# A change to a kernel

A Trainium2 kernel in raw Bass. Each change is traced through the code before it is run; then its result is given, and at the end why.

## The inputs

From the reference program:

~~~python
kernel_name = 'mk_conv_preact_d4_conv_nchw256_r2_007c32'
~~~

The reference program's inputs, by name, type and shape:

~~~text
x: float32 [2, 128, 48, 48]
L0_conv_pw_w: float32 [128, 128]
L0_conv_off_w: float32 [18, 128]
L0_conv_off_b: float32 [18]
L0_conv_dw_w: float32 [128, 3, 3]
L1_conv_w1: float32 [32, 128]
L1_conv_b1: float32 [32]
L1_conv_gamma: float32 [32]
L1_conv_beta: float32 [32]
L1_conv_w2: float32 [6272, 32]
L1_conv_b2: float32 [6272]
L2_conv_w_om: float32 [27, 128, 3, 3]
L2_conv_b_om: float32 [27]
L2_conv_w_dc: float32 [128, 128, 3, 3]
L2_conv_b_dc: float32 [128]
L3_conv_Wq: float32 [128, 128]
L3_conv_Wk: float32 [128, 128]
L3_conv_Wv: float32 [128, 128]
L3_conv_Wo: float32 [128, 128]
~~~

## The kernel

This version passes the check below. Parts that the changes do not touch are left out, as marked.

~~~python
from contextlib import ExitStack
import numpy as np
import concourse.bass as bass
from concourse import mybir
F32 = mybir.dt.float32
BF16 = mybir.dt.bfloat16
I32 = mybir.dt.int32
ALU = mybir.AluOpType
ACT = mybir.ActivationFunctionType
AX = mybir.AxisListType
B, C, H, W = 2, 128, 48, 48
S = H * W
N = B * S
GROUP = 4
ROWS = 8
CH = ROWS * W
NCH = S // CH
BANK = 512
K2 = 9
PW = 50
# ... lines 21 to 30 left out
RO = 32
# ... lines 32 to 39 left out
RP = 3 * RED
WQ = 4
HEADS, HD = 8, 16
NH = B * HEADS
KT = S // 128
QC = CH
# ... lines 46 to 57 stand in the diff
    def link(self, ins):
        self.count += 1
        ins.then_inc(self.sem, 1)
        self.eng.wait_ge(self.sem, self.base + self.count)
def semaphores(ctx, nc, prefix, names):
    return {n: ctx.enter_context(nc.semaphore(f"{prefix}_{n}")) for n in names.split()}
GN_SEMS = "stats means var std norm gchain "
def norm_vector(nc, dve, s, t, write, stats=None, loaded=None):
    chain = Chain(dve, s["gchain"])
# ... lines 67 to 75 left out
        last = nc.vector.bn_aggr(t["mv"][:, b, :], t["bst"][:, b, 0:stats, :].rearrange("p q e -> p (q e)"))
    chain.link(last)
    chain.link(nc.vector.tensor_tensor(t["msq"][:, :], t["mv"][:, :, 0], t["mv"][:, :, 0], ALU.mult))
    nc.vector.tensor_tensor(t["mv"][:, :, 1], t["mv"][:, :, 1], t["msq"][:, :], ALU.add).then_inc(s["stats"], 1)
# ... lines 80 to 89 left out
    nc.tensor.matmul(t["ps"][:, 0, 0:2 * B], t["gavg"][:, :], t["mv"][:, :, :].rearrange("p b e -> p (b e)"),
                     start=True, stop=True).then_inc(s["means"], 1)
# ... lines 92 to 94 left out
def window(img, b, r, ky, kx):
    at = (ROWS * r + ky) * PW + kx
# ... lines 97 to 100 left out
def sampling_layer(nc, g, modulated):
    TURNS = B * TILES // SLOTS
    with ExitStack() as ctx:
        def sb(name, shape, dt=F32):
            return ctx.enter_context(nc.sbuf_tensor(f"l{2 * modulated}_{name}", shape, dt))
        s = semaphores(ctx, nc, f"l{2 * modulated}", SAMPLE_SEMS)
        t = g
        ps = g["ps"]
# ... lines 109 to 127 left out
        else:
            wk = sb("wk", [128, K2, 128])
            offw, offb = g["off_w"], g["off_b"]
            xg = sb("xg", [128, N])
# ... lines 132 to 136 left out
        with nc.Block() as block:
# ... lines 138 to 146 left out
                        pool.sem_inc(s["passed"], 1)
# ... lines 148 to 252 left out
            def _(dve):
# ... lines 254 to 305 left out
                def sum_corners(turn, slot):
                    i = turn * SLOTS + slot
                    for gr in range(GROUPS):
                        dve.wait_ge(s["first_corner"], GROUPS * i + (gr + 1))
                        for j in range(1, 4):
                            for k in range(gr * GK, (gr + 1) * GK):
                                last = nc.vector.scalar_tensor_tensor(
# ... lines 313 to 408 left out
def involution_layer(nc, g):
    with ExitStack() as ctx:
        def sb(name, shape, dt=F32):
            return ctx.enter_context(nc.sbuf_tensor(f"l1_{name}", shape, dt))
        s = semaphores(ctx, nc, "l1", INV_SEMS)
        ps = g["ps"]
        xg = sb("xg", [128, N])
# ... lines 416 to 424 left out
        first = sb("first", [RP, 2, CH], BF16)
# ... lines 426 to 429 left out
        RING = K7
        ACC = 7
        PAIRS = B * NCH // 2
        TP, RW = 2 * TAPS, 2 * K7
# ... lines 434 to 449 left out
        with nc.Block() as block:
# ... lines 451 to 508 left out
            def _(dve):
# ... lines 510 to 541 left out
                def into_x(c):
                    xt = g["x"][:, bass.ds(c * CH, CH)]
                    nc.vector.tensor_tensor(xt, ps[:, ACC, 0:CH], xt, ALU.add).then_inc(s["added"], 1)
                STEPS = {2: (take_rest, 0), 5: (third_part, 0), 8: (take_rest, 1), 11: (third_part, 1)}
                def rows(pair, b, r2, first=False, last=False):
                    for row in range(RW):
                        half, ky = divmod(row, K7)
                        if row in STEPS and not last:
                            step, h = STEPS[row]
                            step(pair * 2 + (2 + h), h)
                        for kx in range(K7):
                            if kx == kind(row - 2)[2][0]:
                                dve.wait_ge(s["acc_mm"], pair * RW + (row + 1))
                            elif kx in ADDS_READING and not (first and row < 2):
                                dve.wait_ge(s["psum"], pair * pool_adds(RW) + (pool_adds(row - 2) + ADDS_READING[kx]))
                            dve.wait_ge(s["wgt_mm"], pair * TP + (row * K7 + kx + 1))
                            src = flat[:, bass.ds(b * IN + r2 * (2 * ROWS * IW) + (half * ROWS + ky) * IW,
                                                  ROWS * IW)] \
                                .rearrange("p (r w) -> p r w", w=IW)[:, :, kx:kx + W]
                            nc.vector.tensor_tensor(
                                prod[:, row % 2, kx, :].rearrange("p (r w) -> p r w", w=W),
                                ps[:, kx, 0:CH].rearrange("p (r w) -> p r w", w=W), src, ALU.mult) \
                                .then_inc(s["products"], 1)
                        if kind(row)[1]:
                            dve.wait_ge(s["products"], pair * TP + (row * K7 + K7 - 1 + RING))
                            nc.vector.tensor_tensor(prod[:, row % 2, 5, :], prod[:, row % 2, 5, :],
                                                    prod[:, row % 2, 4, :], ALU.add).then_inc(s["dsum"], 1)
                        if row == 1 and not first:
                            dve.wait_ge(s["acc_mm"], pair * RW + 2)
                            into_x(pair * 2 - 1)
                        if row == K7 + 1:
                            dve.wait_ge(s["acc_mm"], pair * RW + (K7 + 2))
                            into_x(pair * 2)
# ... lines 575 to 584 left out
            def _(pe):
# ... lines 586 to 595 left out
                def weights(pair, row, kx):
                    tap, k = row * K7 + kx, row * K7 % TAPS + kx
                    at = bass.ds(pair * (2 * CH) + (row // K7) * CH, CH)
# ... lines 599 to 603 left out
                def add(pair, row):
                    pe.wait_ge(s["psum"], pair * pool_adds(RW) + pool_adds(row + 1))
                    pe.wait_ge(s["dsum"], pair * vector_adds(RW) + vector_adds(row + 1))
                    pe.wait_ge(s["products"], pair * TP + ((row + 1) * K7 + RING))
# ... lines 608 to 614 left out
                def rows(pair, first):
                    pe.wait_ge(s["prepared"], pair * 2 + 2)
                    for row in range(RW):
                        for kx in range(K7):
                            weights(pair, row, kx)
                            if kx == ADD_AT and not (first and row < 2):
                                add(pair, row - 2)
                rows(0, True)
                with pe.Fori(1, PAIRS) as pair:
# ... lines 624 to 632 stand in the diff
            return ctx.enter_context(nc.sbuf_tensor(f"l3_{name}", shape, dt))
        s = semaphores(ctx, nc, "l3", ATT_SEMS)
        ps = g["ps"]
        xg = sb("xg", [128, N])
        part = sb("part", [128, B, 2, 3, S], BF16)
        rest = sb("rest", [128, 2, CH])
        v_all = sb("v_all", [128, NH, KT, HD])
        v_s = sb("v_s", [128, 2, KT, 32])
# ... lines 641 to 679 stand in the diff
        with nc.Block() as block:
            @block.sync
            def _(sp):
                def store(b):
                    for side in range(2):
                        sp.wait_ge(s["split"], (2 * b + side + 1) * NCH)
                        for p in range(3):
# ... lines 687 to 724 stand in the diff
                    sp.dma_start(out[b, :, r * CH:(r + 1) * CH], g["x"][:, c * CH:(c + 1) * CH]).then_inc(s["saved"], 16)
                sp.wait_ge(s["saved"], 16 * B * NCH)
            @block.gpsimd
            def _(pool):
                chain = Chain(pool, s["pchain"])
                chain.link(nc.gpsimd.memset(v_s[:, :, :, HD:32], 0.0))
                chain.link(nc.gpsimd.memset(ks[KROWS:KROWS + MROWS, :, :], 1.0))
                chain.link(nc.gpsimd.memset(o_s[:, :], 1.0))
                chain.link(nc.gpsimd.tensor_copy(identb[:, :], g["ident"][:, :]))
                nc.gpsimd.memset(v_s[:, :, :, HD:HD + 1], 1.0).then_inc(s["const"], 1)
                for b in range(B):
                    for side in range(2):
                        for r in range(NCH):
                            n = (2 * b + side) * NCH + r
                            pool.wait_ge(s["part2"], 2 * n + 2)
# ... lines 740 to 790 stand in the diff
                norm_scalar(nc, act, s, g)
                for b in range(B):
                    for side in range(2):
                        for r in range(NCH):
                            n = (2 * b + side) * NCH + r
                            act.wait_ge(s["proj"], n + 1)
# ... lines 797 to 847 stand in the diff
                    return nc.vector.tensor_scalar(xg[:, b * S:(b + 1) * S], g["x"][:, b * S:(b + 1) * S],
                                                   mean, rstd, ALU.subtract, ALU.mult)
                norm_vector(nc, dve, s, g, write, stats=TILES)
                for b in range(B):
                    for side in range(2):
                        for r in range(NCH):
                            n = (2 * b + side) * NCH + r
                            p0, p1 = (part[:, b, side, i, r * CH:(r + 1) * CH] for i in range(2))
                            dve.wait_ge(s["part1"], n + 1)
                            if n >= 2:
                                dve.wait_ge(s["split"], n - 1)
                            nc.vector.scalar_tensor_tensor(rest[:, n % 2, :], ps[:, n % 2, 0:CH],
                                                           HD ** -0.5 if side == 0 else 1.0, p0,
# ... lines 861 to 925 stand in the diff
                norm_tensor(nc, pe, s, g)
                for b in range(B):
                    pe.wait_ge(s["norm"], b + 1)
                    for side in range(2):
                        for r in range(NCH):
                            n = (2 * b + side) * NCH + r
                            if n >= 2:
                                pe.wait_ge(s["part2"], 2 * n - 3)
                            nc.tensor.matmul(ps[:, n % 2, 0:CH], g["wqk"][:, side, :],
                                             xg[:, b * S + r * CH:b * S + (r + 1) * CH],
# ... lines 936 to 1063 stand in the diff
    ("w1", [128, RP]), ("b1", [RP, 1]), ("gamma", [RP, 1]), ("beta", [RP, 1]),
    ("w2", [WQ * RED, TAPS * C // WQ]), ("b2", [TAPS, C]),
    ("w_om", [128, K2, RO]), ("b_om", [OT * RO, 1]), ("w_dc", [128, K2, 128]), ("b_dc", [128, 1]),
    ("wqk", [128, 2, 128]), ("wv", [128, 128]), ("wo", [128, 128]),
]
FIRST = 7
def load_first(sp, g):
    for b in range(B):
        sp.dma_start(g["x"][:, b * S:(b + 1) * S], g["in_x"][b, :, :]).then_inc(g["x_loaded"][b], 16)
    for name, shape in CONSTS[:FIRST]:
        sp.dma_start(g[name][:], g["consts"][name]).then_inc(g["first_loaded"], 16)
def load_rest(sp, g):
    for name, shape in CONSTS[FIRST:]:
        sp.dma_start(g[name][:], g["consts"][name]).then_inc(g["rest_loaded"], 16)
def split_weights(nc, dve, g):
    dve.wait_ge(g["rest_loaded"], 16 * (len(CONSTS) - FIRST))
    chain = Chain(dve, g["split"])
# ... lines 1081 to 1108 left out
        g["ps"] = ctx.enter_context(nc.psum_tensor("ps", [128, 8, BANK], F32))
# ... lines 1110 to 1127 left out
def lay_out(i):
# ... lines 1129 to 1131 left out
    base = np.stack([pos[:, :, None] // W - 1 + tap // 3, pos[:, :, None] % W - 1 + tap % 3], -1)
# ... lines 1133 to 1169 left out
~~~

## The check

Each version is built for the chip and then run in the instruction-level simulator with its race detector on. The run must end, and the outputs must be finite and agree with the reference within bounds. A version can fail by a data race, a semaphore race, a deadlock, NaN or inf, wrong values, a read of memory that it has not written, or a refusal by the build. The simulator fills memory that was never written with NaN and refuses most reads of bytes that still belong to an earlier tile.

## Change 1, to the kernel above

~~~diff
--- before.py
+++ after.py
@@ -46,12 +46,23 @@
 NQC = S // QC
 CHUNKS = NH * NQC
 CT = 4
-AHEAD = CT + 1
+BATCHES = CHUNKS // CT
+V_TILES = N // 128
+WPB = KT // 2
+WINDOWS = BATCHES * WPB
+WPC = 9
+WIDES = 4
+ALL_WIDES = CHUNKS * WPC
+LEAD = (CT + 1) * WPC
+ROWS_WARM = (14, 23, 32, 41)
+ROWS_AT = (0, 3, 5, 7)
+TURN_AT = 2
+Z_AT = (0, 1, 2, 3, 4, 5, 6, 7)
+ST_RING, AB, AB_RING, AV = 3, 3, 2, 7
 Q_PARTS = (0, 0, 0, 1, 1, 2)
 K_PARTS = (0, 1, 2, 0, 1, 0)
 KROWS = len(Q_PARTS) * HD
 MROWS = 3
-ERING = 3
 class Chain:
     def __init__(self, eng, sem):
         self.eng, self.sem, self.count, self.base = eng, sem, 0, 0
@@ -624,9 +635,39 @@
                     rows(pair, False)
                 add(PAIRS, -2)
                 add(PAIRS, -1)
-ATT_SEMS = GN_SEMS + ("const proj part1 part2 split v_mm v_all stored kmax0 kmax1 key0 key1 query0 query1 query2 "
-                      "v_slot st_mm exp av_mm a_mm max negmax nsplit rows_mm rows o_sb ot_mm ochain out z_in "
-                      "zt_mm zt z_mm z_added saved pchain passed")
+ATT_SEMS = GN_SEMS + ("const proj part1 part2 split stored kmax0 kmax1 key0 key1 query0 query1 query2 "
+                      "v_slot st_full st_free ab_full ab_free av_mm negmax nsplit o_sb ochain out z_in "
+                      "z_added saved pchain")
+class Entries:
+    def __init__(self):
+        self.st, self.ab = {}, {}
+        for n in range(LEAD):
+            self.ab["max", n] = len(self.ab)
+            if n < V_TILES:
+                self.st["value", n] = len(self.st)
+            if n in ROWS_WARM:
+                self.st["rows", ROWS_WARM.index(n)] = len(self.st)
+        for w in range(WINDOWS):
+            gb, at = divmod(w, WPB)
+            if at == TURN_AT and gb:
+                self.ab["turn", gb - 1] = len(self.ab)
+            if gb == BATCHES - 1 and at in Z_AT:
+                self.st["z", Z_AT.index(at)] = len(self.st)
+            for j in range(WIDES):
+                if wide_of(w, j) < ALL_WIDES:
+                    self.ab["max", wide_of(w, j)] = len(self.ab)
+                for i in (2 * j, 2 * j + 1):
+                    self.st["score", w, i] = len(self.st)
+            if gb == BATCHES - 1 and at in Z_AT:
+                self.ab["z", Z_AT.index(at)] = len(self.ab)
+            if at in ROWS_AT and gb < BATCHES - 1:
+                self.st["rows", (gb + 1) * CT + ROWS_AT.index(at)] = len(self.st)
+        self.ab["turn", BATCHES - 1] = len(self.ab)
+        for c in range(len(Z_AT), B * NCH):
+            self.st["z", c] = len(self.st)
+            self.ab["z", c] = len(self.ab)
+def wide_of(w, j):
+    return LEAD + WIDES * w + j
 def attention_layer(nc, g, out):
     with ExitStack() as ctx:
         def sb(name, shape, dt=F32):
@@ -641,39 +682,42 @@
         qs = sb("qs", [KROWS + MROWS, 3, CT * QC], BF16)
         ks = sb("ks", [KROWS + MROWS, 2, S], BF16)
         ka = sb("ka", [KROWS, 2, S], BF16)
-        e = sb("e", [128, ERING, CT, QC])
-        mx = sb("mx", [128, 2, 3, NQC])
+        e = sb("e", [128, 2, 2 * CT, QC])
+        mx = sb("mx", [128, 2, 3, 3])
         nm = sb("nm", [128, 2, 3])
         nr = sb("nr", [128, 2, 3])
         nsp = sb("nsp", [128, 2, 3, MROWS], BF16)
         identb = sb("identb", [128, 128], BF16)
         o_s = sb("o_s", [128, QC])
         rec = sb("rec", [128, 3, CT])
-        o_t = sb("o_t", [128, CT + CHUNKS, 3, HD])
         z_in = sb("z_in", [128, 2, 3, C])
         z_t = sb("z_t", [128, 2, CH])
+        o_t = xg[:, :].rearrange("p (g i d) -> p g i d", i=3, d=HD)
         stack = nc.dram_tensor("qk_parts", [2 * 3 * B * 128, S], BF16).ap()
-        ST, AB, AV, MISC = 0, 3, 6, 7
-        RING = 3
         kmax = [s["kmax0"], s["kmax1"]]
         key = [s["key0"], s["key1"]]
         query = [s["query0"], s["query1"], s["query2"]]
         KEY_LOADS = 16 * len(K_PARTS)
-        PIECES = [[(0, 0, 0, CT * QC)],
-                  [(0, CT * QC, 0, S - CT * QC), (1, 0, S - CT * QC, 2 * CT * QC - S)],
-                  [(1, 2 * CT * QC - S, 0, CT * QC)]]
-        BATCHES = len(PIECES)
-        PAIRS = NH // 2
-        UNITS = CT * KT
-        V_TILES = N // 128
-        ROWS_AT = (1, 6, 10, 15)
-        TURN_AT = 3
-        Z_AT = {5 + 2 * c: c for c in range(NCH)}
-        def z_banks(c):
-            return (AB if c < NCH else ST + c % 2), AB + 1 + c % 2
+        no = Entries()
+        def pieces(gb):
+            at = 0
+            while at < CT * QC:
+                head, q0 = divmod(gb * CT * QC + at, S)
+                n = min(CT * QC - at, S - q0)
+                yield head, q0, at, n
+                at += n
+        QUERY_LOADS = [16 * len(Q_PARTS) * len(list(pieces(gb))) for gb in range(BATCHES)]
+        def query_total(gb):
+            return sum(QUERY_LOADS[gb % 3:gb + 1:3])
+        def last_batch(head):
+            return ((head + 1) * NQC - 1) // CT
+        def st_bank(n):
+            return n % ST_RING
+        def ab_bank(n):
+            return AB + 2 * (n % AB_RING)
         def gather_heads(engine, c):
             b, r = divmod(c, NCH)
-            g0 = CT + b * HEADS * NQC + r
+            g0 = b * HEADS * NQC + r
             return engine.tensor_copy(
                 z_in[:, c % 2, :, :].rearrange("p i (h d) -> p i h d", d=HD),
                 o_t[:, g0:g0 + (HEADS - 1) * NQC + 1:NQC, :, :].rearrange("p h i d -> p i h d"))
@@ -687,38 +731,38 @@
                             r0 = (side * 3 + p) * B * 128 + b * 128
                             sp.dma_start(stack[r0:r0 + 128, :], part[:, b, side, p, :]).then_inc(s["stored"], 16)
                     sp.wait_ge(s["stored"], 16 * 3 * 2 * (b + 1))
-                def keys(n, tile, slot, sem):
+                def keys(n, tile, sem):
                     for i, p in enumerate(K_PARTS):
-                        sp.dma_start(tile[HD * i:HD * (i + 1), slot, :],
-                                     stack[bass.ds(n * HD + (3 + p) * B * 128, HD), :]).then_inc(sem[slot], 16)
-                def queries(m, k):
-                    for head, q0, at, n in PIECES[k]:
+                        r0 = (3 + p) * B * 128 + n * HD
+                        sp.dma_start(tile[HD * i:HD * (i + 1), n % 2, :], stack[r0:r0 + HD, :]) \
+                            .then_inc(sem[n % 2], 16)
+                def queries(gb):
+                    for head, q0, at, n in pieces(gb):
                         for i, p in enumerate(Q_PARTS):
-                            sp.dma_start(qs[HD * i:HD * (i + 1), k, at:at + n],
-                                         stack[bass.ds(m * (2 * HD) + (head * HD + p * B * 128), HD), q0:q0 + n]) \
-                                .then_inc(query[k], 16)
+                            r0 = p * B * 128 + head * HD
+                            sp.dma_start(qs[HD * i:HD * (i + 1), gb % 3, at:at + n], stack[r0:r0 + HD, q0:q0 + n]) \
+                                .then_inc(query[gb % 3], 16)
                 store(0)
-                queries(0, 0)
-                keys(0, ka, 0, kmax)
-                queries(0, 1)
-                keys(0, ks, 0, key)
-                keys(1, ka, 1, kmax)
-                keys(1, ks, 1, key)
-                queries(0, 2)
+                queries(0)
+                keys(0, ka, kmax)
+                queries(1)
+                keys(0, ks, key)
+                keys(1, ka, kmax)
+                keys(1, ks, key)
+                queries(2)
                 store(1)
-                with sp.Fori(0, PAIRS - 1) as m:
-                    sp.wait_ge(s["a_mm"], m * (2 * NQC * KT) + NQC * KT)
-                    keys(m * 2 + 2, ka, 0, kmax)
-                    sp.wait_ge(s["st_mm"], m * (BATCHES * UNITS) + UNITS)
-                    queries(m + 1, 0)
-                    sp.wait_ge(s["a_mm"], m * (2 * NQC * KT) + 2 * NQC * KT)
-                    keys(m * 2 + 3, ka, 1, kmax)
-                    sp.wait_ge(s["st_mm"], m * (BATCHES * UNITS) + 2 * UNITS)
-                    keys(m * 2 + 2, ks, 0, key)
-                    queries(m + 1, 1)
-                    sp.wait_ge(s["st_mm"], m * (BATCHES * UNITS) + 3 * UNITS)
-                    queries(m + 1, 2)
-                    keys(m * 2 + 3, ks, 1, key)
+                for gb in range(BATCHES):
+                    for n in range(2, NH):
+                        if (NQC * (n - 1) * WPC - LEAD) // (WIDES * WPB) == gb - 1:
+                            sp.wait_ge(s["ab_full"], no.ab["max", NQC * (n - 1) * WPC - 1] + 1)
+                            keys(n, ka, kmax)
+                    if gb and gb + 2 < BATCHES:
+                        sp.wait_ge(s["st_full"], no.st["score", gb * WPB - 1, 2 * CT - 1] + 1)
+                        queries(gb + 2)
+                    for n in range(2, NH):
+                        if last_batch(n - 2) == gb - 1:
+                            sp.wait_ge(s["st_full"], no.st["score", gb * WPB - 1, 2 * CT - 1] + 1)
+                            keys(n, ks, key)
                 for c in range(B * NCH):
                     sp.wait_ge(s["z_added"], c + 1)
                     b, r = divmod(c, NCH)
@@ -740,51 +784,39 @@
                             nc.gpsimd.tensor_tensor(part[:, b, side, 2, r * CH:(r + 1) * CH], rest[:, n % 2, :],
                                                     part[:, b, side, 1, r * CH:(r + 1) * CH], ALU.subtract) \
                                 .then_inc(s["split"], 1)
-                def take_v(n, slot):
-                    nc.gpsimd.tensor_copy(
-                        v_s[:, slot, :, 0:HD],
-                        v_all[:, :, :, :].rearrange("p n t d -> p (n t d)")[:, bass.ds(n * (KT * HD), KT * HD)]
-                        .rearrange("p (t d) -> p t d", d=HD)).then_inc(s["v_slot"], 1)
-                def split_max(ga, slot):
+                pool.wait_ge(s["const"], 1)
+                def take_v(n):
+                    nc.gpsimd.tensor_copy(v_s[:, n % 2, :, 0:HD], v_all[:, n, :, :]).then_inc(s["v_slot"], 1)
+                def split_max(ga):
+                    slot = ga % 2
                     pool.wait_ge(s["negmax"], ga + 1)
-                    pool.sem_inc(s["passed"], 1)
+                    if ga >= 2:
+                        pool.wait_ge(s["st_full"], no.st["rows", ga - 2] + 1)
                     n1, n2, n3 = (nsp[:, slot, :, i] for i in range(3))
                     chain.link(nc.gpsimd.tensor_copy(n1, nm[:, slot, :]))
                     chain.link(nc.gpsimd.tensor_tensor(nr[:, slot, :], nm[:, slot, :], n1, ALU.subtract))
-                    pool.sem_inc(s["passed"], 1)
                     chain.link(nc.gpsimd.tensor_copy(n2, nr[:, slot, :]))
                     nc.gpsimd.tensor_tensor(n3, nr[:, slot, :], n2, ALU.subtract).then_inc(s["nsplit"], 1)
-                for ga in range(AHEAD):
-                    if ga >= 2:
-                        pool.wait_ge(s["rows_mm"], ga - 1)
-                    split_max(ga, ga % 2)
-                pool.wait_ge(s["v_all"], V_TILES)
-                pool.wait_ge(s["const"], 1)
-                pool.sem_inc(s["passed"], 1)
-                take_v(0, 0)
-                def pair(m, last):
-                    for k in range(BATCHES):
-                        if k == 0 or (k == 2 and not last):
-                            pool.wait_ge(s["av_mm"], m * (BATCHES * KT) + (k * KT + ERING))
-                            pool.sem_inc(s["passed"], 1)
-                            take_v(m * 2 + 1 + k // 2, 1 - k // 2)
-                        for i in range(CT):
-                            ahead = k * CT + i + AHEAD
-                            if not (last and ahead >= 2 * NQC):
-                                pool.wait_ge(s["rows_mm"], m * (2 * NQC) + (ahead - 1))
-                                split_max(m * (2 * NQC) + ahead, ahead % 2)
-                start = chain.count
-                with pool.Fori(0, PAIRS - 1) as m:
-                    chain.base = m * (3 * 2 * NQC)
-                    pair(m, False)
-                links = chain.count - start
-                assert links == 3 * 2 * NQC
-                chain.base, chain.count = 0, start + links * (PAIRS - 1)
-                pair(PAIRS - 1, True)
-                pool.wait_ge(s["out"], PAIRS * BATCHES // B + 2)
-                for c in range(NCH):
+                for ga in range(CT):
+                    split_max(ga)
+                pool.wait_ge(s["st_free"], no.st["value", V_TILES - 1] + 1)
+                take_v(0)
+                take_v(1)
+                split_max(CT)
+                for gb in range(BATCHES):
+                    for i in range(CT):
+                        ga = gb * CT + CT + 1 + i
+                        if ga < CHUNKS:
+                            split_max(ga)
+                        if i == 0:
+                            for n in range(2, NH):
+                                if last_batch(n - 2) == gb - 1:
+                                    pool.wait_ge(s["av_mm"], gb * WPB)
+                                    take_v(n)
+                pool.wait_ge(s["out"], BATCHES - 1)
+                for c in range(len(Z_AT)):
                     if c >= 2:
-                        pool.wait_ge(s["zt_mm"], c - 1)
+                        pool.wait_ge(s["st_full"], no.st["z", c - 2] + 1)
                     gather_heads(nc.gpsimd, c).then_inc(s["z_in"], 1)
             @block.scalar
             def _(act):
@@ -797,51 +829,54 @@
                             nc.scalar.activation(part[:, b, side, 0, r * CH:(r + 1) * CH], ps[:, n % 2, 0:CH],
                                                  ACT.Copy, scale=HD ** -0.5 if side == 0 else 1.0) \
                                 .then_inc(s["part1"], 1)
-                def take_values(n):
+                act.wait_ge(s["const"], 1)
+                def take_value(n):
                     b, t = divmod(n, TILES)
-                    act.wait_ge(s["v_mm"], n + 1)
+                    at = no.st["value", n]
+                    act.wait_ge(s["st_full"], at + 1)
                     nc.scalar.copy(v_all[:, b * HEADS:(b + 1) * HEADS, t, :],
-                                   ps[:, ST + n % 2, 0:128].rearrange("p (h d) -> p h d", d=HD)) \
-                        .then_inc(s["v_all"], 1)
-                act.wait_ge(s["const"], 1)
-                act.sem_inc(s["exp"], RING)
-                def exp(step, kt, i):
-                    slot = kt % ERING
-                    act.wait_ge(s["st_mm"], step * CT + (i + 1))
-                    act.wait_ge(s["av_mm"], step + 1)
-                    nc.scalar.activation(e[:, slot, i, :], ps[:, ST + (kt * CT + i) % RING, 0:QC], ACT.Exp).then_inc(s["exp"], 1)
-                def rows(gr, slot, i):
-                    act.wait_ge(s["rows_mm"], gr + 1)
-                    nc.scalar.copy(qs[KROWS:KROWS + MROWS, slot, i * QC:(i + 1) * QC],
-                                   ps[KROWS:KROWS + MROWS, MISC, 0:QC]).then_inc(s["rows"], 1)
-                for ga in range(AHEAD):
-                    for n in range(ga * KT // 2, min((ga + 1) * KT // 2, V_TILES)):
-                        take_values(n)
-                    if ga:
-                        rows(ga - 1, 0, ga - 1)
-                for i in range(CT):
-                    exp(0, 0, i)
-                def pair(m, last):
-                    for k in range(BATCHES):
-                        gb = m * BATCHES + k
-                        end = last and k == BATCHES - 1
-                        for kt in range(KT):
-                            if not (end and kt == KT - 1):
-                                for i in range(CT):
-                                    exp(gb * KT + (kt + 1), kt + 1, i)
-                            if kt in ROWS_AT and not end:
-                                i = ROWS_AT.index(kt)
-                                rows(gb * CT + (CT + i), (k + 1) % BATCHES, i)
-                        act.wait_ge(s["av_mm"], gb * KT + (KT + ERING))
-                        act.wait_ge(s["ot_mm"], gb + 1)
-                        nc.scalar.copy(o_s[:, :], ps[:, AV, 0:QC]).then_inc(s["o_sb"], 1)
-                with act.Fori(0, PAIRS - 1) as m:
-                    pair(m, False)
-                pair(PAIRS - 1, True)
-                for c in range(NCH, B * NCH):
-                    act.wait_ge(s["zt_mm"], c + 1)
-                    act.wait_ge(s["z_mm"], c - 1)
-                    nc.scalar.copy(z_t[:, c % 2, :], ps[:, z_banks(c)[0], 0:CH]).then_inc(s["zt"], 1)
+                                   ps[:, st_bank(at), 0:128].rearrange("p (h d) -> p h d", d=HD)) \
+                        .then_inc(s["st_free"], 1)
+                def exp(w, i):
+                    at = no.st["score", w, i]
+                    act.wait_ge(s["st_full"], at + 1)
+                    if w >= 2:
+                        act.wait_ge(s["av_mm"], w - 1)
+                    nc.scalar.activation(e[:, w % 2, i, :], ps[:, st_bank(at), 0:QC], ACT.Exp).then_inc(s["st_free"], 1)
+                def take_rows(ga):
+                    at = no.st["rows", ga]
+                    act.wait_ge(s["st_full"], at + 1)
+                    nc.scalar.copy(qs[KROWS:KROWS + MROWS, ga // CT % 3, ga % CT * QC:(ga % CT + 1) * QC],
+                                   ps[KROWS:KROWS + MROWS, st_bank(at), 0:QC]).then_inc(s["st_free"], 1)
+                def take_sums(gb):
+                    act.wait_ge(s["av_mm"], (gb + 1) * WPB)
+                    if gb:
+                        act.wait_ge(s["ab_full"], no.ab["turn", gb - 1] + 1)
+                    nc.scalar.copy(o_s[:, :], ps[:, AV, 0:QC]).then_inc(s["o_sb"], 1)
+                def take_z(c):
+                    at = no.st["z", c]
+                    act.wait_ge(s["st_full"], at + 1)
+                    if c >= 2:
+                        act.wait_ge(s["ab_full"], no.ab["z", c - 2] + 1)
+                    nc.scalar.copy(z_t[:, c % 2, :], ps[:, st_bank(at), 0:CH]).then_inc(s["st_free"], 1)
+                for n in range(LEAD):
+                    if n < V_TILES:
+                        take_value(n)
+                    if n in ROWS_WARM:
+                        take_rows(ROWS_WARM.index(n))
+                for w in range(WINDOWS):
+                    gb, at = divmod(w, WPB)
+                    if gb == BATCHES - 1 and at in Z_AT:
+                        take_z(Z_AT.index(at))
+                    for i in range(2 * CT):
+                        exp(w, i)
+                    if at == 0 and gb:
+                        take_sums(gb - 1)
+                    if at in ROWS_AT and gb < BATCHES - 1:
+                        take_rows((gb + 1) * CT + ROWS_AT.index(at))
+                take_sums(BATCHES - 1)
+                for c in range(len(Z_AT), B * NCH):
+                    take_z(c)
             @block.vector
             def _(dve):
                 def write(b, mean, rstd):
@@ -861,65 +896,52 @@
                                                            ALU.mult, ALU.subtract).then_inc(s["part2"], 1)
                             dve.wait_ge(s["part2"], 2 * n + 1)
                             nc.vector.tensor_copy(p1, rest[:, n % 2, :]).then_inc(s["part2"], 1)
-                dve.sem_inc(s["max"], RING)
-                def reduce(ga, slot, u):
-                    dve.wait_ge(s["a_mm"], ga * KT + (u + 1))
-                    nc.vector.tensor_reduce(mx[:, slot, u // NQC, u % NQC:u % NQC + 1],
-                                            ps[:, AB + u % RING, 0:CH], AX.X, ALU.max).then_inc(s["max"], 1)
-                    if u == KT - 1:
-                        dve.wait_ge(s["max"], ga * KT + (KT + RING))
-                        nc.vector.tensor_reduce(nm[:, slot, :], mx[:, slot, :, :], AX.X, ALU.max, negate=True) \
+                def reduce(n):
+                    ga, u = divmod(n, WPC)
+                    at = no.ab["max", n]
+                    if u == 0 and ga >= 2:
+                        dve.wait_ge(s["nsplit"], ga - 1)
+                    dve.wait_ge(s["ab_full"], at + 1)
+                    nc.vector.tensor_reduce(mx[:, ga % 2, u // 3, u % 3:u % 3 + 1],
+                                            ps[:, ab_bank(at):ab_bank(at) + 2, 0:CH], AX.XY, ALU.max) \
+                        .then_inc(s["ab_free"], 1)
+                    if u == WPC - 1:
+                        dve.wait_ge(s["ab_free"], at + 1)
+                        nc.vector.tensor_reduce(nm[:, ga % 2, :], mx[:, ga % 2, :, :], AX.X, ALU.max, negate=True) \
                             .then_inc(s["negmax"], 1)
-                for ga in range(AHEAD):
-                    if ga >= 2:
-                        dve.wait_ge(s["nsplit"], ga - 1)
-                    for u in range(KT):
-                        reduce(ga, ga % 2, u)
-                def normalise(at):
-                    dve.wait_ge(s["ot_mm"], at + 1)
-                    sums = ps[:, MISC, 0:3 * 128].rearrange("p (t i d) -> p t i d", t=3, d=32)
+                def normalise(gb):
+                    at = no.ab["turn", gb]
+                    dve.wait_ge(s["ab_full"], at + 1)
+                    sums = ps[:, ab_bank(at), 0:3 * 128].rearrange("p (t i d) -> p t i d", t=3, d=32)
                     nc.vector.reciprocal(rec[:, :, :], sums[:, :, :, HD]).then_inc(s["ochain"], 1)
-                    dve.wait_ge(s["ochain"], at + 1)
-                    size = CT * 3 * HD
+                    dve.wait_ge(s["ochain"], gb + 1)
                     nc.vector.tensor_tensor(
-                        o_t[:, :, :, :].rearrange("p g t d -> p (g t d)")[:, bass.ds(at * size, size)]
-                        .rearrange("p (i t d) -> p t i d", t=3, d=HD),
+                        o_t[:, gb * CT:(gb + 1) * CT, :, :].rearrange("p i t d -> p t i d"),
                         sums[:, :, :, 0:HD], rec[:, :, :].unsqueeze(3).to_broadcast([128, 3, CT, HD]), ALU.mult) \
-                        .then_inc(s["out"], 1)
-                def pair(m, last):
-                    for k in range(BATCHES):
-                        for kt in range(KT):
-                            for i in range(CT):
-                                ahead, u = divmod(k * UNITS + kt * CT + i, KT)
-                                ahead += AHEAD
-                                if not (last and ahead >= 2 * NQC):
-                                    if u == 2:
-                                        dve.wait_ge(s["nsplit"], m * (2 * NQC) + (ahead - 1))
-                                    reduce(m * (2 * NQC) + ahead, ahead % 2, u)
-                                if kt == TURN_AT + 1 and i == 0:
-                                    normalise(m * BATCHES + k)
-                            if last and k == BATCHES - 1:
-                                if kt in Z_AT:
-                                    c = Z_AT[kt]
-                                    dve.wait_ge(s["zt_mm"], c + 1)
-                                    nc.vector.tensor_copy(z_t[:, c % 2, :], ps[:, z_banks(c)[0], 0:CH]) \
-                                        .then_inc(s["zt"], 1)
-                                if kt - 1 in Z_AT:
-                                    add_z(Z_AT[kt - 1])
+                        .then_inc(s["ab_free"], 1)
                 def add_z(c):
-                    dve.wait_ge(s["z_mm"], c + 1)
+                    at = no.ab["z", c]
+                    dve.wait_ge(s["ab_full"], at + 1)
                     xt = g["x"][:, c * CH:(c + 1) * CH]
-                    nc.vector.tensor_tensor(xt, ps[:, z_banks(c)[1], 0:CH], xt, ALU.add).then_inc(s["z_added"], 1)
-                with dve.Fori(0, PAIRS - 1) as m:
-                    pair(m, False)
-                pair(PAIRS - 1, True)
-                normalise(PAIRS * BATCHES)
-                dve.wait_ge(s["out"], PAIRS * BATCHES + 2)
-                for c in range(NCH, B * NCH + 2):
+                    nc.vector.tensor_tensor(xt, ps[:, ab_bank(at), 0:CH], xt, ALU.add).then_inc(s["ab_free"], 1)
+                for n in range(LEAD):
+                    reduce(n)
+                for w in range(WINDOWS):
+                    gb, at = divmod(w, WPB)
+                    if at == TURN_AT and gb:
+                        normalise(gb - 1)
+                    for j in range(WIDES):
+                        if wide_of(w, j) < ALL_WIDES:
+                            reduce(wide_of(w, j))
+                    if gb == BATCHES - 1 and at in Z_AT:
+                        add_z(Z_AT.index(at))
+                normalise(BATCHES - 1)
+                dve.wait_ge(s["ab_free"], no.ab["turn", BATCHES - 1] + 1)
+                for c in range(len(Z_AT), B * NCH + 2):
                     if c < B * NCH:
-                        dve.wait_ge(s["zt_mm"], c - 1)
+                        dve.wait_ge(s["st_full"], no.st["z", c - 2] + 1)
                         gather_heads(nc.vector, c).then_inc(s["z_in"], 1)
-                    if c >= NCH + 2:
+                    if c >= len(Z_AT) + 2:
                         add_z(c - 2)
             @block.tensor
             def _(pe):
@@ -936,128 +958,116 @@
                                              start=True, stop=True).then_inc(s["proj"], 1)
                 pe.wait_ge(s["part2"], 2 * 2 * B * NCH)
                 pe.wait_ge(s["const"], 1)
-                pe.sem_inc(s["av_mm"], ERING)
-                def scores(m, step, chunk, kt):
-                    i = chunk % CT
-                    if chunk % NQC == 0 and kt == 0:
-                        pe.wait_ge(key[chunk // NQC % 2], m * KEY_LOADS + (chunk // NQC // 2 + 1) * KEY_LOADS)
-                    pe.wait_ge(s["exp"], step * CT + (i + 1))
-                    nc.tensor.matmul(ps[:, ST + (kt * CT + i) % RING, 0:QC], ks[:, chunk // NQC % 2, kt * 128:(kt + 1) * 128],
-                                     qs[:, chunk // CT % BATCHES, i * QC:(i + 1) * QC], start=True, stop=True) \
-                        .then_inc(s["st_mm"], 1)
-                def by_query(m, chunk, u):
-                    if chunk % CT == 0 and u == 0:
-                        turn, slot = divmod(chunk // CT, BATCHES)
-                        loads = 16 * len(Q_PARTS) * len(PIECES[slot])
-                        pe.wait_ge(query[slot], m * loads + (turn + 1) * loads)
-                    if chunk % NQC == 0 and u == 0:
-                        pe.wait_ge(kmax[chunk // NQC % 2], m * KEY_LOADS + (chunk // NQC // 2 + 1) * KEY_LOADS)
-                    pe.wait_ge(s["max"], m * (2 * NQC * KT) + (chunk * KT + u + 1))
-                    q0 = chunk % CT * QC + (u // NQC) * 128
-                    nc.tensor.matmul(ps[:, AB + u % RING, 0:CH], qs[0:KROWS, chunk // CT % BATCHES, q0:q0 + 128],
-                                     ka[:, chunk // NQC % 2, (u % NQC) * CH:(u % NQC + 1) * CH],
-                                     start=True, stop=True).then_inc(s["a_mm"], 1)
-                def rows(gr, slot):
-                    pe.wait_ge(s["nsplit"], gr + 1)
+                def enter_st(at):
+                    if at >= ST_RING:
+                        pe.wait_ge(s["st_free"], at - ST_RING + 1)
+                    return st_bank(at)
+                def enter_ab(at):
+                    if at >= AB_RING:
+                        pe.wait_ge(s["ab_free"], at - AB_RING + 1)
+                    return ab_bank(at)
+                def score(w, i):
+                    gb, at = divmod(w, WPB)
+                    kt, j = 2 * at + i // CT, i % CT
+                    head, first = divmod(gb * CT + j, NQC)
+                    if i < CT and at == 0 and (first == 0 or j == 0):
+                        pe.wait_ge(key[head % 2], (head // 2 + 1) * KEY_LOADS)
+                    if i == 0 and at == 0:
+                        pe.wait_ge(s["st_free"], no.st["rows", gb * CT + CT - 1] + 1)
+                    bank = enter_st(no.st["score", w, i])
+                    nc.tensor.matmul(ps[:, bank, 0:QC], ks[:, head % 2, kt * 128:(kt + 1) * 128],
+                                     qs[:, gb % 3, j * QC:(j + 1) * QC], start=True, stop=True) \
+                        .then_inc(s["st_full"], 1)
+                def by_query(n):
+                    ga, u = divmod(n, WPC)
+                    head = ga // NQC
+                    if u == 0 and ga % CT == 0:
+                        pe.wait_ge(query[ga // CT % 3], query_total(ga // CT))
+                    if u == 0 and ga % NQC == 0:
+                        pe.wait_ge(kmax[head % 2], (head // 2 + 1) * KEY_LOADS)
+                    bank = enter_ab(no.ab["max", n])
+                    q0 = ga % CT * QC + u // 3 * 128
+                    for h in range(2):
+                        k0 = (u % 3 * 2 + h) * CH
+                        last = nc.tensor.matmul(ps[:, bank + h, 0:CH], qs[0:KROWS, ga // CT % 3, q0:q0 + 128],
+                                                ka[:, head % 2, k0:k0 + CH], start=True, stop=True)
+                    last.then_inc(s["ab_full"], 1)
+                def rows(ga):
+                    pe.wait_ge(s["nsplit"], ga + 1)
+                    bank = enter_st(no.st["rows", ga])
                     for i in range(3):
-                        last = nc.tensor.matmul(ps[KROWS:KROWS + MROWS, MISC, i * 128:(i + 1) * 128],
-                                                nsp[:, slot, i, :], identb[:, :], start=True, stop=True,
+                        last = nc.tensor.matmul(ps[KROWS:KROWS + MROWS, bank, i * 128:(i + 1) * 128],
+                                                nsp[:, ga % 2, i, :], identb[:, :], start=True, stop=True,
                                                 tile_position=(0, KROWS))
-                    last.then_inc(s["rows_mm"], 1)
+                    last.then_inc(s["st_full"], 1)
+                def weigh(w):
+                    gb, at = divmod(w, WPB)
+                    pe.wait_ge(s["st_free"], no.st["score", w, 2 * CT - 1] + 1)
+                    if at == 0:
+                        if gb:
+                            pe.wait_ge(s["o_sb"], gb)
+                        pe.wait_ge(s["v_slot"], (gb * CT + CT - 1) // NQC + 1)
+                    for h in range(2):
+                        for i in range(CT):
+                            last = nc.tensor.matmul(ps[32 * i:32 * i + 32, AV, 0:QC],
+                                                    v_s[:, (gb * CT + i) // NQC % 2, 2 * at + h, :],
+                                                    e[:, w % 2, h * CT + i, :],
+                                                    start=(at == 0 and h == 0), stop=(at == WPB - 1 and h == 1),
+                                                    tile_position=(0, 32 * i))
+                    last.then_inc(s["av_mm"], 1)
                 def turn_sums(gb):
+                    pe.wait_ge(s["o_sb"], gb + 1)
+                    bank = enter_ab(no.ab["turn", gb])
                     for i in range(3):
-                        last = nc.tensor.transpose(ps[:, MISC, i * 128:(i + 1) * 128], o_s[:, i * 128:(i + 1) * 128],
+                        last = nc.tensor.transpose(ps[:, bank, i * 128:(i + 1) * 128], o_s[:, i * 128:(i + 1) * 128],
                                                    g["ident"][:, :])
-                    last.then_inc(s["ot_mm"], 1)
-                def values(n):
-                    if n >= 2:
-                        pe.wait_ge(s["v_all"], n - 1)
-                    nc.tensor.matmul(ps[:, ST + n % 2, 0:128], xg[:, n * 128:(n + 1) * 128], g["wv"][:, :],
-                                     start=True, stop=True).then_inc(s["v_mm"], 1)
-                for ga in range(AHEAD):
-                    for u in range(KT):
-                        by_query(0, ga, u)
-                        if u % 2 and ga * KT + u < 2 * V_TILES:
-                            values((ga * KT + u) // 2)
-                    if ga:
-                        if ga >= 2:
-                            pe.wait_ge(s["rows"], ga - 1)
-                        rows(ga - 1, (ga - 1) % 2)
-                pe.wait_ge(s["rows"], CT)
-                pe.wait_ge(s["v_all"], V_TILES)
-                for i in range(CT):
-                    scores(0, 0, i, 0)
-                def pair(m, last):
-                    for k in range(BATCHES):
-                        gb = m * BATCHES + k
-                        end = last and k == BATCHES - 1
-                        if k < 2:
-                            pe.wait_ge(s["v_slot"], m * 2 + (k + 1))
-                        for kt in range(KT):
-                            if kt == KT - 1 and not end:
-                                pe.wait_ge(s["rows"], gb * CT + 2 * CT)
-                            for i in range(CT):
-                                ahead, u = divmod(k * UNITS + kt * CT + i, KT)
-                                if not (last and ahead + AHEAD >= 2 * NQC):
-                                    by_query(m, ahead + AHEAD, u)
-                                if kt + 1 < KT:
-                                    scores(m, gb * KT + (kt + 1), k * CT + i, kt + 1)
-                                elif not end:
-                                    scores(m, gb * KT + KT, (k + 1) * CT + i, 0)
-                            pe.wait_ge(s["exp"], gb * UNITS + (CT * (kt + 1) + RING))
-                            if kt == 0:
-                                pe.wait_ge(s["o_sb"], gb + 1)
-                            for i in range(CT):
-                                last_mm = nc.tensor.matmul(
-                                    ps[32 * i:32 * i + 32, AV, 0:QC], v_s[:, (k * CT + i) // NQC, kt, :],
-                                    e[:, kt % ERING, i, :],
-                                    start=(kt == 0), stop=(kt == KT - 1), tile_position=(0, 32 * i))
-                            last_mm.then_inc(s["av_mm"], 1)
-                            if kt in ROWS_AT and not end:
-                                i = ROWS_AT.index(kt)
-                                pe.wait_ge(s["rows"], gb * CT + (CT + i))
-                                pe.wait_ge(s["out"], gb + (kt > TURN_AT) + 1)
-                                rows(gb * CT + (CT + i), (CT + i) % 2)
-                            if kt == TURN_AT:
-                                if not end:
-                                    pe.wait_ge(s["rows"], gb * CT + (CT + 1))
-                                turn_sums(gb)
-                            if end:
-                                if kt - 1 in Z_AT:
-                                    project(Z_AT[kt - 1])
-                                if kt in Z_AT:
-                                    turn_heads(Z_AT[kt])
+                    last.then_inc(s["ab_full"], 1)
+                def value(n):
+                    bank = enter_st(no.st["value", n])
+                    nc.tensor.matmul(ps[:, bank, 0:128], xg[:, n * 128:(n + 1) * 128], g["wv"][:, :],
+                                     start=True, stop=True).then_inc(s["st_full"], 1)
                 def turn_heads(c):
                     pe.wait_ge(s["z_in"], c + 1)
-                    if c == 0:
-                        pe.wait_ge(s["max"], CHUNKS * KT + RING)
-                    elif c <= NCH:
-                        pe.wait_ge(s["zt"], c)
-                    else:
-                        pe.wait_ge(s["zt"], c - 1)
+                    bank = enter_st(no.st["z", c])
                     for i in range(3):
-                        last = nc.tensor.transpose(ps[:, z_banks(c)[0], i * 128:(i + 1) * 128], z_in[:, c % 2, i, :],
+                        last = nc.tensor.transpose(ps[:, bank, i * 128:(i + 1) * 128], z_in[:, c % 2, i, :],
                                                    g["ident"][:, :])
-                    last.then_inc(s["zt_mm"], 1)
+                    last.then_inc(s["st_full"], 1)
                 def project(c):
-                    pe.wait_ge(s["zt"], c + 1)
-                    if c >= 2:
-                        pe.wait_ge(s["z_added"], c - 1)
-                    nc.tensor.matmul(ps[:, z_banks(c)[1], 0:CH], g["wo"][:, :], z_t[:, c % 2, :],
-                                     start=True, stop=True).then_inc(s["z_mm"], 1)
-                pe.sem_inc(s["o_sb"], 1)
-                pe.sem_inc(s["out"], 1)
-                with pe.Fori(0, PAIRS - 1) as m:
-                    pair(m, False)
-                pair(PAIRS - 1, True)
-                pe.wait_ge(s["o_sb"], PAIRS * BATCHES + 1)
-                pe.wait_ge(s["out"], PAIRS * BATCHES + 1)
-                turn_sums(PAIRS * BATCHES)
-                turn_heads(NCH)
-                for c in range(NCH, B * NCH):
-                    if c + 1 < B * NCH:
-                        turn_heads(c + 1)
-                    project(c)
+                    pe.wait_ge(s["st_free"], no.st["z", c] + 1)
+                    bank = enter_ab(no.ab["z", c])
+                    nc.tensor.matmul(ps[:, bank, 0:CH], g["wo"][:, :], z_t[:, c % 2, :],
+                                     start=True, stop=True).then_inc(s["ab_full"], 1)
+                for n in range(LEAD):
+                    by_query(n)
+                    if n < V_TILES:
+                        value(n)
+                    if n in ROWS_WARM:
+                        rows(ROWS_WARM.index(n))
+                for w in range(WINDOWS):
+                    gb, at = divmod(w, WPB)
+                    if at == TURN_AT and gb:
+                        turn_sums(gb - 1)
+                    if gb == BATCHES - 1 and at in Z_AT:
+                        turn_heads(Z_AT.index(at))
+                    for j in range(WIDES):
+                        if wide_of(w, j) < ALL_WIDES:
+                            by_query(wide_of(w, j))
+                        score(w, 2 * j)
+                        score(w, 2 * j + 1)
+                    if gb == BATCHES - 1 and at in Z_AT:
+                        project(Z_AT.index(at))
+                    if w:
+                        weigh(w - 1)
+                    if at in ROWS_AT and gb < BATCHES - 1:
+                        rows((gb + 1) * CT + ROWS_AT.index(at))
+                weigh(WINDOWS - 1)
+                turn_sums(BATCHES - 1)
+                for c in range(len(Z_AT), B * NCH + 1):
+                    if c < B * NCH:
+                        turn_heads(c)
+                    if c > len(Z_AT):
+                        project(c - 1)
 CONSTS = [
     ("ident", [128, 128]), ("gavg", [128, 128]), ("base", [128, TILES * 2 * K2]),
     ("pw", [128, 128]), ("off_w", [128, 1, RO]), ("off_b", [OT * RO, 1]), ("dw", [128, K2]),
~~~

### Trace

1. Hunks in order.
 - Constants: AHEAD and ERING go. New are BATCHES=24, V_TILES=36, WPB=9, WINDOWS=216, WPC=9, ALL_WIDES=864, LEAD=45, and PSUM rings ST (banks 0-2), AB (pairs 3-4 and 5-6), AV (bank 7).
 - ATT_SEMS: names replaced by `st_full st_free ab_full ab_free`; `out`, `z_in`, `ochain` and `o_sb` stay. New `Entries` numbers the ring uses.
 - Buffers: `e` is [128,2,8,384], `mx` is [..3,3], and `o_t` becomes a view of `xg`.
 - sync: key and query loads are unrolled, with new waits.
 - gpsimd: `take_v`, `split_max`, and the final gather behind `out`.
 - scalar: values, exp, rows and z_t, all counted in `st_free`, and sums, counted in `o_sb`.
 - vector: wide reduces over two banks, `normalise` and `add_z`, all counted in `ab_free`.
 - tensor: all loops unrolled, with ring entries through `enter_st` and `enter_ab`.

2. Space and shapes. `e` grows from 18432 to 24576 bytes per partition. The separate `o_t` of 100*48*4 = 19200 bytes disappears, so the total shrinks. The view is 96*3*16 = 4608 = N columns, which fits `xg`.

3. Does the numbering in `Entries` match issue and consumption order? In the warm-up, PE issues `by_query(n)`, `value(n)`, `rows`; Entries lists max, value, rows. In a window, PE issues turn, z heads, then wide/score/score four times, project, weigh, rows, and Entries has the same order on each ring. ACT frees z, scores, rows; DVE frees turn, maxes, z. In the tail, st z 8..11 and ab z 8..11 rise alike on both sides. All `st_free` increments are ACT's and all `ab_free` increments are DVE's, so each count names one entry.

4. AB wide writes. `by_query` puts two matmuls in banks 3 and 4 (or 5 and 6), and only the second increments. The tensor engine page of the Trainium skill says matmuls complete in program order, so `ab_full` covers both. The reduce reads [128,2,384] and writes one column of `mx`. For chunk 0, u=0..8 fills `mx[:,0,u//3,u%3]`; the `nm` reduce waits `ab_free >= at+1`, which covers all nine. Re-entry waits `ab_free >= at-1`. These are ordered.

5. Does the `o_t` alias overwrite `xg` too early? The first write is `normalise(0)` behind `ab_full` of turn 0, issued in window 11. The last `xg` read is `value(35)` in the warm-up, earlier in PE order, so the in-order completion closes this.

6. Key and query loads.
 - Iteration gb=1: `(54-45)//36 = 0`, so `keys(2, ka)` waits for wide 53, the last of head 0. Head 2 is first needed at wide 108, window 15, batch 1.
 - For n=4, 117//36 = 3 gives gb=4; wide 216 falls in window 42, also batch 4. No cycle.
 - `keys(2, ks)` is issued at gb=2 after batch 1; head 2 scores start in batch 3.
 - `queries(gb+2)` reuses slot (gb-1)%3 after batch gb-1's last score. Thresholds are cumulative totals of whole loads (96 per key load).

7. Can Pool and PE block each other mid-run? At gb=2 Pool does `split_max(13)` and then `take_v(2)`. Chunk 13's ninth wide is in window 20, after `weigh(18)` in window 19. That weigh needs `v_slot >= (8+3)//6+1 = 2`, which the warm-up supplies. `v_slot >= 3` is first asked in batch 3. Likewise n=3 is taken at gb=3 and needed in batch 4. For rows, chunk 4gb+5 finishes in window offset 2 and its `rows` comes at offset 3. No cycle here.

8. e, AV and o_s. `exp(w)` waits `av_mm >= w-1`, which is weigh(w-2), issued in PE window w-1. `take_sums(gb-1)` waits `av_mm >= 9*gb`; weigh(9gb) waits `o_sb >= gb`. Bank 7 is not restarted while it is being read. `turn_sums` waits on `o_sb`, and the next `o_s` write waits on the turn's `ab_full`. Closed.

9. The final gather. Pool has `pool.wait_ge(s["out"], BATCHES - 1)`, so it needs 23 increments of `out`. Who supplies them? The old `normalise` ended `.then_inc(s["out"], 1)`, and this is a removed line. The new one increments `ochain` on the reciprocal and ends `.then_inc(s["ab_free"], 1)` on the multiply that writes `o_t`. The old `pe.sem_inc(s["out"], 1)` is removed too.

10. Is there any other incrementer? A search of the new text goes engine by engine.
 - sync increments stored, kmax, key, query and saved.
 - gpsimd increments pchain, const, split, v_slot, nsplit and z_in.
 - scalar increments part1, st_free and o_sb.
 - vector increments part2, ab_free, negmax, ochain and z_in.
 - tensor increments proj, st_full, ab_full and av_mm.

 The shared `norm_*` helpers have lines left out, but their own names come from GN_SEMS, which has no `out`; their printed increments are `stats` and `means`. The semaphores are created per layer under the prefix "l3", so another layer cannot reach this one. Every line of the attention engines after normalisation is printed. `out` therefore stays 0.

11. Consequence. Pool finishes its batch loop (split_max up to 95, take_v up to 15) and stops on `out >= 23`, so `gather_heads(nc.gpsimd, 0)` never increments `z_in`. At window 207 (batch 23, at=0, and 0 in Z_AT) PE calls `turn_heads(0)` and waits `z_in >= 1`. The vector engine's own `z_in` increments come only in its tail, after `add_z(0)` and `normalise(23)`, which need PE's entries. ACT waits in `take_z(0)` for `st_full`, DVE waits for `ab_full`, and SP waits for `z_added`, which nothing increments either, since `add_z` now increments `ab_free`.

12. That is a second missing increment: `sp.wait_ge(s["z_added"], c + 1)` has no producer, so the output stores would never be issued even if Pool got through.

13. Weighing. The rings, aliases and loads traced before window 207 are ordered, so no race or bad read was found that is met first. The stop on `out` is certain on every schedule, and the one on `z_added` stands behind it. The forecast is that the run hangs, with Pool waiting on a semaphore that no printed instruction increments.

Verdict before the run: it deadlocks (chance of passing: 3 in 100).

### Result

The version deadlocked.

~~~text
DeadlockException: Deadlock detected!
simulate(): machine quiescent with 26 timeline(s) still parked — deadlock:
  core 0 I-13513: parked on SemWait { wait: SyncWait { sync_type: semaphore, id: 226, ant_name: Some("l3_st_full"), wait_mode: sem_ge_imm, wait_value: Some(1789), wait_reg: None }, receive_overhead_ns: 8 }
  core 0 I-16008: parked on SemWait { wait: SyncWait { sync_type: semaphore, id: 228, ant_name: Some("l3_ab_full"), wait_mode: sem_ge_imm, wait_value: Some(887), wait_reg: None }, receive_overhead_ns: 7 }
  core 0 I-24657: parked on SemWait { wait: SyncWait { sync_type: semaphore, id: 236, ant_name: Some("l3_z_in"), wait_mode: sem_ge_imm, wait_value: Some(1), wait_reg: None }, receive_overhead_ns: 12 }
[cut]
~~~

## Trying a fix

Steps 9 to 12 found it: PE's `l3_z_in` >= 1 is `turn_heads(0)`; 1789 and 887 are `z` 0's `st_full` and `ab_full`. Restoring 23 `out` counts still deadlocks: `turn_sums(22)` comes in window 209, after `turn_heads(0)`. Each gather needs its own turn; stores need `ab_free`.

~~~diff
--- before.py
+++ after.py
@@ -765,5 +765,5 @@
                             keys(n, ks, key)
                 for c in range(B * NCH):
-                    sp.wait_ge(s["z_added"], c + 1)
+                    sp.wait_ge(s["ab_free"], no.ab["z", c] + 1)
                     b, r = divmod(c, NCH)
                     sp.dma_start(out[b, :, r * CH:(r + 1) * CH], g["x"][:, c * CH:(c + 1) * CH]).then_inc(s["saved"], 16)
@@ -814,6 +814,8 @@
                                     pool.wait_ge(s["av_mm"], gb * WPB)
                                     take_v(n)
-                pool.wait_ge(s["out"], BATCHES - 1)
                 for c in range(len(Z_AT)):
+                    b, r = divmod(c, NCH)
+                    turn = (((b + 1) * HEADS - 1) * NQC + r) // CT
+                    pool.wait_ge(s["ab_free"], no.ab["turn", turn] + 1)
                     if c >= 2:
                         pool.wait_ge(s["st_full"], no.st["z", c - 2] + 1)
~~~

Gathers 0 to 5 need chunks up to 47, so turns 10 or 11, long finished by window 207. Gathers 6 and 7 need chunks 90 and 91, turn 22, normalised from window 209, ahead of `turn_heads(6)` in 213. Only DVE increments `ab_free`, so its counts name entries exactly. The tail traces without a cycle. The remaining risk is a race or wrong value in the z path, which has never run. Chance of passing: 88 in 100.

The patched version passed the check.

The run confirms that the per-gather turn waits and the per-store waits on `ab_free` let the kernel end race-free with correct outputs; it was not run on a chip. The patch cures the fault and gives up no planned overlap, since each gather waits only for its last chunk's turn. Neither hunk was tested alone, nor was restoring the 23 `out` counts. `out` and `z_added` stay allocated, unused.

## Why change 1 failed

The deciding rule is in the code: a wait needs a producer that can run. Before the change `normalise` counted `out` on its multiply, `pe.sem_inc(s["out"], 1)` added one, and Pool asked for `PAIRS * BATCHES // B + 2` = 14, which that one and `normalise(0)` to `normalise(12)` supply. `z_added` was raised by `add_z`. A chip would hang too, since the semaphore never rises in the program itself.

The trace in hindsight. Steps 9 to 11 decided it, by the right cause, and they hold, except that step 10 names only `stats` and `means` as the helpers' printed increments; the printed `chain.link` calls in `norm_vector` also raise `gchain`, which does not touch `out`. The trace did not test whether 23 could be reached had `normalise` still counted; by the code its increments alone could not reach it, since the 23rd would be that of `normalise(22)`, whose turn PE issues only after `turn_heads(0)`. Step 12's second fault, `z_added`, was real in the code, and the patched version removes that wait. Steps 3 to 8 are supported in the simulator by the patched version, whose rings, aliases and loads are the same. Step 10 leaned on the left-out lines of the `norm_*` helpers, with GN_SEMS naming no `out`.

To carry over. When a rewrite moves increments from named semaphores to ring counters, list for every remaining wait its incrementer, and check that the count it asks for is reached before any instruction that this wait itself holds back.
